# A change to a kernel

A Trainium2 kernel in raw Bass. Each change is traced through the code before it is run; then its result is given, and at the end why.

## The inputs

From the reference program:

~~~python
kernel_name = 'mk_gps_d1_gnn_r8_c06a70'
~~~

The reference program's inputs, by name, type and shape:

~~~text
x: float32 [6250, 512]
src: int32 [100000]
dst: int32 [100000]
L0_gnn_W_src: float32 [512, 512]
L0_gnn_b_src: float32 [512]
L0_gnn_W_dst: float32 [512, 512]
L0_gnn_b_dst: float32 [512]
L0_gnn_W_val: float32 [512, 512]
L0_gnn_b_val: float32 [512]
L0_gnn_attn_l: float32 [8, 64]
L0_gnn_attn_r: float32 [8, 64]
L0_mix_W_qkv: float32 [512, 1536]
L0_mix_random_matrix: float32 [64, 32]
L0_mix_W_out: float32 [512, 512]
L0_mix_b_out: float32 [512]
L0_ffn_Wr: float32 [512, 8]
L0_ffn_W1: float32 [8, 512, 256]
L0_ffn_W2: float32 [8, 256, 512]
~~~

## The kernel

This version passes the check below. Parts that the changes do not touch are left out, as marked.

~~~python
from contextlib import ExitStack
import numpy as np
import concourse.bass as bass
from concourse import mybir
F32 = mybir.dt.float32
F32R = mybir.dt.float32r
I32 = mybir.dt.int32
U16 = mybir.dt.uint16
U32 = mybir.dt.uint32
BF16 = mybir.dt.bfloat16
ALU = mybir.AluOpType
ACT = mybir.ActivationFunctionType
AX = mybir.AxisListType
ENGINE = mybir.EngineType
P = 128
N, D, E = 6250, 512, 100000
H, HF = 8, 64
HD = 32
X, XF = 8, 256
KC = D // P
NT = -(-N // P)
NP = NT * P
CH = 16
CJ = -(-E // (P * CH))
ET = CH * CJ
EP = ET * P
CL = CJ * P
ST = ET + NT - 1
BIG = 1.0e30
ROUND = 1.5 * 2.0 ** 23
NEG_SLOPE = 0.2
LN_EPS = 1e-5
U = 16
# ... lines 34 to 37 left out
SETUP_DMAS, WEIGHT_DMAS, EXPERT_DMAS = 9, 7, 7
RG = 7
NG = NT // RG
TOP = 2
CAP = NP
XT = (TOP * NP - X) // P + X
SPARE = 8
ROWS = X * CAP + SPARE * P
assert NT % RG == 0 and XT <= P and XT - (TOP * NP) // P <= SPARE and ROWS < 2 ** 16 and XT % 4 == 1
assert NT % 4 == 1 and ST % U == 0 and SG % 2 == 0 and U % (2 * V) == 0 and NT % 2 == 1
SEMAPHORES = (
    "dst_scan_in", "dst_stepped", "el_idx", "el_in0", "el_in1", "el_kept", "el_stored",
    "ends_stepped", "ends_tp", "er_carried", "er_got", "er_hot", "er_hot_t", "er_kept", "er_mm",
    "er_split", "er_summed", "er_tp", "experts_in", "fin_st0", "fin_st1", "fold_mm", "fold_out",
# ... lines 52 to 58 stand in the diff
    "pj_vout", "pj_x0", "pj_x1", "pj_xhi", "pj_xn", "pj_xt", "pw_hi", "pw_lo", "r_zeroed",
    "row_back", "row_in", "row_v", "sc_mm", "sc_out", "sc_tp", "sc_xn", "sc_xt", "scan_done",
    "scan_ends", "scan_v", "setup_in", "sm", "sm_diff", "st_agg", "st_eps", "st_inv", "st_seen",
    "st_x0", "st_x1", "st_x2", "st_x3", "step_idx", "step_mm", "step_pv", "tab_begun", "tab_d",
    "tab_k", "tab_mm", "tile_out", "tile_sum", "tp_el", "tp_el_out", "tp_m", "tp_m_out", "v_set",
    "w_hi", "w_lo", "weights_in", "wo_in", "pj_x2", "pj_x3")
GATHERED = 16 * (ST // U)
def quarter(j, n=NT, u=4):
    return 16 * ((n - 1 - j) // u + 1)
def chained(first, count, *users):
    done, table = count, {}
    for name, n in users:
        table[name] = (first, done)
        done += n
    return table
# ... lines 74 to 92 stand in the diff
    **chained("st_inv", NT, ("jn_inv", NT)),
    **chained("sc_xn", NT, ("jn_xn", NT)),
    **chained("st_seen", NT, ("jn_bn", NT)),
}
def turns(eng, body, n=NT, u=2, peeled=1):
    for t in range(u * peeled):
        body(t, t % u, t // u)
    with eng.Fori(peeled, n // u) as i:
        for j in range(u):
            body(i * u + j, j, i)
    for t in range(n // u * u, n):
        body(t, t % u, t // u)
def wait_past(eng, sem, t, lag):
    if not isinstance(t, int) or t >= lag:
        eng.wait_ge(sem, t + (1 - lag))
def not_last(t):
    return not (isinstance(t, int) and t == NT - 1)
def later(t, lag):
    return not isinstance(t, int) or t >= lag
def gps_layer(nc, x, src_cols, dst_cols, dst_rows, w_src, b_src, w_dst, b_dst, w_val, b_val, attn_l,
              attn_r, w_qk_t, w_v, r_mat, w_out, b_out, w_r, w_1, w_2, out):
    el_table = nc.dram_tensor("el_table", (NP, H), F32, kind="Internal").ap()
    v_table = nc.dram_tensor("v_table", (NP, D), F32, kind="Internal").ap()
# ... lines 116 to 124 stand in the diff
        def sb(name, shape, dt=F32):
            return ctx.enter_context(nc.sbuf_tensor(name, shape, dt))
        def sem(name):
            return ctx.enter_context(nc.semaphore(name))
        ident = sb("ident", [P, P])
        ident_b = sb("ident_b", [P, P], BF16)
        col_no = sb("col_no", [P, P])
        ones = sb("ones", [P, P])
        zeros = sb("zeros", [1, D], BF16)
        ends_of = sb("ends_of", [P, 2, ET], I32)
        ends_step = sb("ends_step", [P, 2, ST], I32)
# ... lines 136 to 139 left out
        k_tab = sb("k_tab", [1, ST], U16)
        d_tab = sb("d_tab", [1, ST], U16)
        keep_tab = sb("keep_tab", [1, ST], U16)
        turn_tab = sb("turn_tab", [1, ST], U16)
# ... lines 144 to 163 left out
        wr_at = 2 * KC * X * XF
# ... lines 165 to 169 left out
        xt_at = wr_at + KC * X
        rows_at = xt_at + 4 * D + 4 * XF
        w1_at, w2_at = ARENA - 2 * KC * X * XF, ARENA - KC * X * XF
        sb("rows_room", [P, w1_at - rows_at])
        w1_lo = [sb(f"w1_lo{c}", [P, X * XF], F32R) for c in range(KC)]
        w2_lo = [sb(f"w2_lo{c}", [P, X * D], F32R) for c in range(2)]
        def at(off, *shape, dt=None):
            n = int(np.prod(shape))
            assert off + n <= ARENA, (off, shape)
            v = arena[:, off:off + n]
            if dt is not None:
                v = v.bitcast(dt)
            if len(shape) == 2:
                v = v.rearrange("p (a b) -> p a b", a=shape[0])
            elif len(shape) == 3:
                v = v.rearrange("p (a b c) -> p a b c", a=shape[0], b=shape[1])
            return v
# ... lines 187 to 214 left out
        assert o <= ARENA, o
# ... lines 216 to 229 left out
        assert o <= 3 * CL + 4
# ... lines 231 to 240 left out
        assert o <= 2 * CL
        wr = at(wr_at, KC, X)
        w1 = at(w1_at, KC, X * XF)
        w2 = at(w2_at, 2, X * D)
        lg_xt = at(xt_at, 2, D)
# ... lines 246 to 264 stand in the diff
        thr = sb("thr", [P, 1])
        ag2 = sb("ag2", [P, 2, 2])
# ... lines 267 to 275 left out
        same = at(0, SG, H * (1 + G)).rearrange("p g (h i) -> p g h i", h=H)
        er_got = at(o, 2, H, 1 + G); o += 2 * H * (1 + G)
        er_run = at(o, 2, H, 1 + G); o += 2 * H * (1 + G)
        assert o <= xs_at
# ... lines 280 to 282 left out
        token_no = sb("token_no", [P, NT], I32)
# ... lines 284 to 289 left out
        sel = sb("sel", [P, 2, RG, X])
        first = sb("first", [P, 2, RG])
# ... lines 292 to 298 stand in the diff
        e_past = sb("e_past", [P, X])
# ... lines 300 to 308 stand in the diff
        er_flat = er_parts[:].rearrange("p t i h -> p (t i h)")
        e_er_flat = at(ph_a, (ET + NT) * H)
        e_el_flat = e_el.rearrange("p k h -> p (k h)")
        bank = [ctx.enter_context(nc.psum_tensor(f"bank{i}", [P, D], F32)) for i in range(7)]
# ... lines 313 to 317 left out
        def s(name):
            name = REUSED.get(name, (name, 0))[0]
            if name not in sems:
                sems[name] = sem(name)
            return sems[name]
        gathered = [s(f"rows_gathered{j}") for j in range(U)]
# ... lines 324 to 326 left out
        def apart(eng, sem_, value):
            if not isinstance(value, int):
                value = eng.to_reg(value)
                eng.wait_ge(s("p_set"), 1)
            eng.wait_ge(sem_, value)
        def past(name, value):
            return s(name), value + REUSED[name][1]
        def by_chunk(w):
            return w.rearrange("(c p) n -> p c n", p=P)
        def bcast(row_ap):
            return row_ap.broadcast_to([P, row_ap.shape[-1]])
        def by_part(w, n):
            return w[:].unsqueeze(1) if n == 1 else w[:]
        def looked_up(engine, table, t, n, top):
            return nc.values_load_multi_w_load_instructions(
                table[0:1, bass.ds(t, n)], engines=(engine,), min_val=0, max_val=top,
                skip_runtime_bounds_check_because="the tables count edge tiles and node tiles, whatever dst holds")[1]
        @block.sync
        def _(sp):
            for dst, src in ((ends_of[:, 0, :], src_cols), (ends_of[:, 1, :], dst_cols), (s_w, by_chunk(w_src)),
                             (s_w2, by_chunk(w_dst)), (s_al, bcast(attn_l)), (s_ar, bcast(attn_r)),
                             (s_bs, bcast(b_src)), (s_bd, bcast(b_dst)),
                             (s_last[0:NT - 1, :].bitcast(I32), dst_cols[P - 1:P, :].broadcast_to([NT - 1, ET]))):
                sp.dma_start(dst, src).then_inc(s("setup_in"), 16)
            def scores(t, j, r):
                wait_past(sp, s("sc_xn"), t, 4)
                sp.dma_start(x4[:, j, :], rows(x, t)).then_inc(s(f"st_x{j}"), 16)
            turns(sp, scores, NT, 4)
            sp.wait_ge(s("sc_out"), NT)
            sp.dma_start(el_table.rearrange("(t p) h -> p t h", p=P), el_er[:, :, 0:H]).then_inc(s("el_stored"), 16)
            def proj(t, j, r):
                wait_past(sp, s("pj_kv"), t, 4)
                sp.dma_start(xs[:, j, :], rows(x, t)).then_inc(s(f"pj_x{j}"), 16)
                if later(t, 1):
                    sp.wait_ge(s("pj_vout"), t)
                    sp.dma_start(rows(v_table, t - 1), vs[:, (j - 1) % 2, :]).then_inc(s(f"pj_st{(j - 1) % 2}"), 16)
            turns(sp, proj, NT, 4)
            sp.wait_ge(s("pj_vout"), NT)
            sp.dma_start(rows(v_table, NT - 1), vs[:, (NT - 1) % 2, :]).then_inc(s("pj_st0"), 16)
            sp.wait_ge(s("pj_q"), NT)
            sp.dma_start(wo, by_chunk(w_out)).then_inc(s("wo_in"), 16)
            def mix_store(t, j):
                sp.wait_ge(s("mx_out"), t + 1)
                sp.dma_start(rows(x_mix, t), xm[:, j, :]).then_inc(s(f"mx_st{j}"), 16)
            def mix(t, j, r):
                if later(t, 4):
                    sp.wait_ge(s(f"mx_st{j}"), r * 16)
                sp.dma_start(xm[:, j, :], rows(x, t)).then_inc(s(f"mx_x{j}"), 16)
                if later(t, 3):
                    mix_store(t - 3, (j + 1) % 4)
            turns(sp, mix, NT, 4)
            for t in range(NT - 3, NT):
                mix_store(t, t % 4)
            for c in range(CH):
                sp.dma_start(dst_scan[c * H:(c + 1) * H, :], dst_rows[c:c + 1, :].broadcast_to([H, CL]))\
                  .then_inc(s("dst_scan_in"), 16)
# ... lines 383 to 390 left out
                sp.dma_start(w2_by[:, c], w_2[:, c * P:(c + 1) * P, :].rearrange("e p n -> p e n")).then_inc(s("experts_in"), 16)
            sp.dma_start(wr, by_chunk(w_r)).then_inc(s("experts_in"), 16)
# ... lines 393 to 406 stand in the diff
                    sp.wait_ge(*past(f"xn_st{j}", 16 * (t // 4)))
                    sp.wait_ge(s("lg_tp"), t - 3)
                sp.dma_start(da[:, j, :], rows(agg, t)[:, 0:D]).then_inc(s(f"jn_a{j}"), 16)
                if t >= 4:
                    sp.wait_ge(*past(f"xm_st{j}", 16 * (t // 4)))
                sp.dma_start(dx[:, j, :], rows(x_mix, t)).then_inc(s(f"jn_b{j}"), 16)
# ... lines 413 to 416 left out
            sp.wait_ge(s("tok_put"), 16 * TOP * NT)
            sp.wait_ge(s("tabs_ready"), 1)
# ... lines 419 to 450 stand in the diff
            pool.memset(ident[:], 0.0).then_inc(s("p_set"), 1)
            pool.memset(ones[:], 1.0).then_inc(s("p_set"), 1)
            pool.memset(zeros[:], 0.0).then_inc(s("p_set"), 1)
            pool.wait_ge(s("p_set"), 1)
            pool.affine_select(out=ident[:], in_=ident[:], compare_op=ALU.not_equal, fill=1.0, base=0,
                               pattern=[[-1, P]], channel_multiplier=1).then_inc(s("p_set"), 1)
            pool.iota(col_no[:], [[1, P]], base=0, channel_multiplier=0, **kw).then_inc(s("p_set"), 1)
            pool.iota(thr[:], [[0, 1]], base=P, channel_multiplier=P, **kw).then_inc(s("p_set"), 1)
            pool.iota(p_no[:], [[0, 1]], base=0, channel_multiplier=1, **kw).then_inc(s("p_set"), 1)
            pool.iota(rank_w[:], [[-1, X]], base=X, channel_multiplier=0, **kw).then_inc(s("p_set"), 1)
            pool.iota(token_no[:], [[P, NT]], base=0, channel_multiplier=1).then_inc(s("p_set"), 1)
            pool.memset(ones_b[:], 1.0).then_inc(s("p_set"), 1)
            pool.iota(s_io, [[1, ST]], base=0, channel_multiplier=0, **kw).then_inc(s("p_set"), 1)
            pool.iota(real_row[:], [[P, NT]], base=0, channel_multiplier=1, **kw).then_inc(s("p_row"), 1)
            pool.wait_ge(s("p_row"), 1)
            pool.tensor_scalar(real_row[:], real_row[:], float(N), None, ALU.is_lt).then_inc(s("p_set"), 1)
            pool.memset(r_diag, 0.0).then_inc(s("r_zeroed"), 1)
            pool.memset(kvt_diag, 0.0).then_inc(s("p_set"), 1)
            pool.memset(ks_diag, 0.0).then_inc(s("p_set"), 1)
            pool.memset(power[:], -0.5).then_inc(s("p_row"), 1)
            pool.wait_ge(s("p_row"), 2)
            def deviation(t, slot, r):
                apart(pool, s("st_agg"), t + 1)
# ... lines 474 to 476 left out
            turns(pool, deviation)
            pool.wait_ge(s("setup_in"), SETUP_DMAS * 16)
            pool.wait_ge(s("el_stored"), 16)
            def keep(t, slot, r):
                pool.wait_ge(s(f"el_in{slot}"), (r + 1) * (16 * CH))
                pool.tensor_copy(e_el_flat[:, bass.ds(t * P, P)], got_el[:, slot].rearrange("p c h -> p (c h)"))\
                    .then_inc(s("el_kept"), 1)
            def gather(t, slot, r):
                wait_past(pool, s("el_kept"), t, 2)
                pool.tensor_copy(idx_el[:, slot, :], ends_of[:, 0, bass.ds(t * CH, CH)])\
                    .then_inc(s("el_idx"), 1)
                apart(pool, s("el_idx"), t + 1)
                for c in range(CH):
                    pool.indirect_dma_start(got_el[:, slot, c, :], None, el_table,
                                            bass.IndirectOffsetOnAxis(ap=idx_el[:, slot, c:c + 1], axis=0))\
                        .then_inc(s(f"el_in{slot}"), 16)
                if later(t, 1):
                    keep(t - 1, 1 - slot, (r - 1 if slot == 0 else r))
            turns(pool, gather, CJ)
# ... lines 496 to 500 left out
            def values(t, j, r):
                if j % 8 == 0:
                    wait_past(pool, s("step_pv"), t, 9)
                    pool.tensor_copy(idx[:, j:j + 8], ends_step[:, 0, bass.ds(t, 8)]).then_inc(s("step_idx"), 1)
                    apart(pool, s("step_idx"), r * (U // 8) + (j // 8 + 1))
                if later(t, U):
                    apart(pool, s("step_pv"), t + (1 - U))
                pool.indirect_dma_start(vg[:, j, :], None, v_table,
                                        bass.IndirectOffsetOnAxis(ap=idx[:, j:j + 1], axis=0))\
# ... lines 510 to 522 stand in the diff
                if t >= 2:
                    pool.wait_ge(*past("jn_xn", t - 1))
                v = ag2[:, t % 2, 1:2]
                pool.tensor_scalar(v, v, LN_EPS, None, ALU.add).then_inc(s("jn_eps"), 1)
                pool.wait_ge(*past("jn_eps", t + 1))
                pool.tensor_tensor(v, v, power[:], ALU.pow).then_inc(s("jn_inv"), 1)
                if t >= LAG:
                    put_tokens(t - LAG)
            for t in range(NT - LAG, NT):
# ... lines 532 to 554 stand in the diff
            for dst, src in ((r_diag[0:HF, 0:HD], r_mat), (r_diag[HF:P, HD:2 * HD], r_mat),
                             (s_wqt, by_chunk(w_qk_t)), (wv, by_chunk(w_val)), (wmv, by_chunk(w_v)),
                             (bv_all, bcast(b_val)), (bo_all[:], bcast(b_out))):
                act.dma_start(dst, src).then_inc(s("weights_in"), 16)
# ... lines 559 to 565 left out
            turns(act, scores)
# ... lines 567 to 577 left out
            def keep_q(t):
                act.wait_ge(s("pj_kv"), t + 1)
                act.activation(q_feat[:, :, bass.ds(t * P, P)], bank[5][:, 0:2 * P].rearrange("p (c t) -> p c t", c=2),
                               ACT.Copy).then_inc(s("pj_qf"), 1)
            def proj(t, slot, r):
                if later(t, 1):
# ... lines 584 to 588 left out
            def edge_ends(t):
                for i, k in enumerate(looked_up(ENGINE.Activation, k_tab, t * U, U, ET - 1)):
                    last = act.activation(ends_step[:, :, bass.ds(t * U + i, 1)], ends_of[:, :, bass.ds(k, 1)], ACT.Copy)
                last.then_inc(s("ends_stepped"), 1)
            act.wait_ge(s("tab_d"), 4)
            act.wait_ge(s("setup_in"), SETUP_DMAS * 16)
            proj_hi(0, 0)
            turns(act, proj)
# ... lines 597 to 647 left out
            def finish(t, slot, r):
# ... lines 649 to 655 left out
                act.activation(den_all[:, bass.ds(t * H, H)], fin[:, slot, D:D + H], ACT.Copy).then_inc(s("den_all"), 1)
                act.dma_start(rows(agg, t), fin[:, slot, :]).then_inc(s(f"fin_st{slot}"), 16)
            turns(act, finish)
# ... lines 659 to 670 left out
            def divided(t):
                j = t % 4
                act.wait_ge(*past(f"jn_a{j}", 16 * (t // 4 + 1)))
                for h in range(H):
                    cols = slice(h * HF, (h + 1) * HF)
                    last = act.activation(da[:, j, cols], da[:, j, cols], ACT.Copy, scale=den_all[:, t * H + h:t * H + h + 1])
# ... lines 677 to 694 left out
            def x_hi(t, slot):
                act.wait_ge(s("e_tp"), t + 1)
                wait_past(act, s("e_hmm"), t, 2)
                act.activation(xt_hi[:, slot, :], bank[slot][:], ACT.Copy).then_inc(s("e_xhi"), 1)
            def expert(t, slot, r):
                act.wait_ge(s("e_hmm"), t + 1)
                wait_past(act, s("e_htp"), t, 2)
                act.activation(hs[:, slot, :], bank[2 + slot][:, 0:XF], ACT.Gelu).then_inc(s("e_gelu"), 1)
                if not (isinstance(t, int) and t == XT - 1):
                    x_hi(t + 1, 1 - slot)
                act.wait_ge(s("e_htp"), t + 1)
                wait_past(act, s("e_ymm"), t, 2)
                act.activation(ht_hi[:, slot, :], bank[4][:, 0:XF], ACT.Copy).then_inc(s("e_hhi"), 1)
            act.wait_ge(s("lg_mm"), NT)
            x_hi(0, 0)
            turns(act, expert, XT)
        @block.vector
        def _(dve):
# ... lines 713 to 718 stand in the diff
            dve.tensor_copy(s_last[0:R_, :], s_last[0:R_, :].bitcast(I32)).then_inc(s("v_set"), 1)
            dve.wait_ge(s("v_set"), 1)
            dve.tensor_scalar(s_d[0:R_, 0:ET], s_last[0:R_, :], thr[0:R_, :], None, ALU.is_lt).then_inc(s("v_set"), 1)
            dve.wait_ge(s("v_set"), 2)
            dve.tensor_reduce(small[0:R_, 0:1], s_d[0:R_, 0:ET], AX.X, ALU.add).then_inc(s("v_set"), 1)
            dve.wait_ge(s("v_set"), 3)
            dve.scalar_tensor_tensor(small[0:R_, 1:2], thr[0:R_, :], 1.0 / P, small[0:R_, 0:1], ALU.mult, ALU.add)\
                .then_inc(s("v_set"), 1)
            dve.wait_ge(s("v_set"), 4)
            dve.tensor_scalar(s_cnt[0:R_, :], s_io[0:R_, :], small[0:R_, 1:2], None, ALU.is_ge).then_inc(s("tab_begun"), 1)
            n = 0
            for w, a, b, lo in ((s_w, s_al, s_bs, 0), (s_w2, s_ar, s_bd, H)):
                for c in range(KC):
                    dve.tensor_tensor(s_tmp[:, c, :], w[:, c, :], a, ALU.mult).then_inc(s("fold_v"), 1)
                n += KC
                dve.wait_ge(s("fold_v"), n)
                dve.tensor_reduce(wlr[:, :, lo:lo + H], s_tmp.rearrange("p c (h f) -> p c h f", f=HF), AX.X, ALU.add)\
# ... lines 736 to 738 left out
                dve.tensor_tensor(s_tmp[:, 0, :], b, a, ALU.mult).then_inc(s("fold_v"), 1)
                n += 1
                dve.wait_ge(s("fold_v"), n)
                dve.tensor_reduce(blr[:, lo:lo + H], s_tmp[:, 0, :].rearrange("p (h f) -> p h f", f=HF), AX.X, ALU.add)\
# ... lines 743 to 746 left out
            dve.tensor_scalar(d128[:, 0:ST // 2], bank[4][:, 0:ST // 2], float(P), None, ALU.mult)
            dve.tensor_scalar(d128[:, ST // 2:], bank[5][:, 0:ST // 2], float(P), None, ALU.mult)
# ... lines 749 to 757 left out
            dve.tensor_scalar(c_row, k_row, 1.0 / CJ, 0.5 / CJ - 0.5, ALU.mult, ALU.add).then_inc(s("tab_k"), 1)
            dve.wait_ge(s("tab_k"), 2)
            dve.tensor_scalar(c_row, c_row, ROUND, -ROUND, ALU.add, ALU.add).then_inc(s("tab_k"), 1)
            dve.tensor_scalar(k_row, k_row, float(CH), None, ALU.mult).then_inc(s("tab_k"), 1)
            dve.wait_ge(s("tab_k"), 4)
            dve.scalar_tensor_tensor(k_row, c_row, float(1 - CH * CJ), k_row, ALU.mult, ALU.add).then_inc(s("tab_k"), 1)
# ... lines 764 to 768 left out
            dve.scalar_tensor_tensor(c_row, s_d[0:1, 0:ST], float(ET), k_row, ALU.add, ALU.subtract).then_inc(s("tab_k"), 1)
            dve.wait_ge(s("tab_k"), 6)
            dve.tensor_tensor(c_row, c_row, s_cnt[0:1, :], ALU.mult).then_inc(s("tab_k"), 1)
# ... lines 772 to 787 left out
            def score_out(t, slot):
                dve.wait_ge(s("sc_mm"), t + 1)
                dve.tensor_tensor(el_er_flat[:, bass.ds(t * 2 * H, 2 * H)], bank[2 + slot][:, 0:2 * H], blr, ALU.add).then_inc(s("sc_out"), 1)
            def scores(t, j, r):
                dve.wait_ge(s(f"st_x{j}"), (r + 1) * 16)
# ... lines 793 to 805 left out
            dve.wait_ge(s("weights_in"), WEIGHT_DMAS * 16)
# ... lines 807 to 871 left out
            def mix(t, j, r):
                slot = j % 2
                dve.wait_ge(s(f"mx_x{j}"), (r + 1) * 16)
# ... lines 875 to 878 left out
                wait_past(dve, s("mx_mm"), t, 2)
                dve.tensor_tensor(qn[slot], q_feat[:, :, bass.ds(t * P, P)],
                                  norm[slot].rearrange("p (c t) -> p c t", c=2), ALU.mult).then_inc(s("mx_qn"), 1)
                if later(t, 1):
                    mix_out(t - 1, (j - 1) % 4, (r if j else r - 1))
            def mix_out(t, j, r):
                dve.wait_ge(s("mx_b"), t + 1)
                dve.wait_ge(s("mx_mm"), t + 1)
# ... lines 887 to 894 left out
            dve.tensor_tensor(same[:, :, :, 2:], by_group[:, :, :, 1:].broadcast_to([P, SG, H, G - 1]),
                              by_group[:, :, :, :G - 1].broadcast_to([P, SG, H, G - 1]), ALU.is_gt).then_inc(s("v_set"), 1)
# ... lines 897 to 901 left out
            def er_sum(g, slot):
                dve.wait_ge(s("er_mm"), g + 1)
                dve.tensor_reduce(er_got[:, slot, :, 1:], bank[slot][:, 0:G * 3 * H].rearrange("p (g i h) -> p h g i", g=G, i=3),
                                  AX.X, ALU.add).then_inc(s("er_got"), 1)
# ... lines 906 to 912 left out
                dve.tensor_tensor_scan(er_run[:, slot].rearrange("p h i -> p (h i)"), same_flat[:, bass.ds(g * n, n)],
                                       er_got[:, slot].rearrange("p h i -> p (h i)"), 0.0, ALU.mult, ALU.add).then_inc(s("er_summed"), 1)
# ... lines 915 to 924 left out
            dve.wait_ge(s("dst_scan_in"), 16 * CH)
# ... lines 926 to 946 left out
            def link(ins):
                nonlocal n
                n += 1
                ins.then_inc(s("row_v"), 1)
                dve.wait_ge(s("row_v"), n)
# ... lines 952 to 989 left out
            dve.scalar_tensor_tensor(e_el, e_el, NEG_SLOPE, e_el, ALU.mult, ALU.max).then_inc(s("sm"), 1)
# ... lines 991 to 993 left out
            dve.scalar_tensor_tensor(e_m, e_m, NEG_SLOPE, e_m, ALU.mult, ALU.max).then_inc(s("sm"), 1)
# ... lines 995 to 998 left out
            def step(t, j, r):
# ... lines 1000 to 1009 left out
                dve.tensor_tensor(pv[:, b, 0:D].rearrange("p (h f) -> p h f", h=H),
                                  vg[:, j, :].rearrange("p (h f) -> p h f", h=H),
                                  e_el_flat[:, bass.ds(k * H, H)].unsqueeze(2).broadcast_to([P, H, HF]),
                                  ALU.mult).then_inc(s("step_pv"), 1)
            turns(dve, step, ST, U)
# ... lines 1015 to 1020 left out
            def join(t):
                j = t % 4
                dve.wait_ge(s("jn_m"), t + 1)
                dve.wait_ge(*past(f"jn_b{j}", 16 * (t // 4 + 1)))
                dve.tensor_tensor(dx[:, j, :], da[:, j, :], dx[:, j, :], ALU.add).then_inc(s("jn_x"), 1)
                dve.wait_ge(s("jn_x"), t + 1)
                dve.bn_stats(bn[:], dx[:, j, :]).then_inc(s("jn_bn"), 1)
                dve.wait_ge(*past("jn_bn", t + 1))
                dve.bn_aggr(ag2[:, t % 2, :], bn[:]).then_inc(s("jn_ag"), 1)
            def normal(t):
                j = t % 4
                dve.wait_ge(*past("jn_inv", t + 1))
                dve.tensor_scalar(da[:, j, :], dx[:, j, :], ag2[:, t % 2, 0:1], ag2[:, t % 2, 1:2], ALU.subtract, ALU.mult)\
                    .then_inc(s("jn_xn"), 1)
            links = 1
            def link(ins):
                nonlocal links
                links += 1
                ins.then_inc(s("rt_link"), 1)
                dve.wait_ge(s("rt_link"), links)
            def over(v, n):
                return v.unsqueeze(2).broadcast_to([P, RG, n])
            def route(g):
                logits = bank[2 + g % 2][:, 0:RG * X].rearrange("p (t e) -> p t e", e=X)
                dve.wait_ge(s("lg_mm"), (g + 1) * RG)
                link(dve.tensor_reduce(lmax[:], logits, AX.X, ALU.max))
                dve.tensor_tensor(pr[:], logits, over(lmax[:], X), ALU.subtract).then_inc(s("rt_sub"), 1)
                dve.wait_ge(s("rt_exp"), g + 1)
                link(dve.tensor_reduce(psum_[:], pr[:], AX.X, ALU.add))
                link(dve.reciprocal(psum_[:], psum_[:]))
                link(dve.tensor_tensor(pr[:], pr[:], over(psum_[:], X), ALU.mult))
                for k in range(TOP):
                    gate = gates[:, g * RG:(g + 1) * RG, k]
                    link(dve.tensor_reduce(gate, pr[:], AX.X, ALU.max))
                    link(dve.tensor_tensor(sel[:, k], pr[:], over(gate, X), ALU.is_equal))
                    link(dve.tensor_tensor(sel[:, k], sel[:, k], rank_w[:].unsqueeze(1).broadcast_to([P, RG, X]), ALU.mult))
                    link(dve.tensor_reduce(first[:, k], sel[:, k], AX.X, ALU.max))
                    link(dve.tensor_tensor(sel[:, k], sel[:, k], over(first[:, k], X), ALU.is_equal))
                    if k == 0:
                        link(dve.scalar_tensor_tensor(pr[:], sel[:, 0], -2.0, pr[:], ALU.mult, ALU.add))
                dve.tensor_tensor(chosen[:], sel[:, 0], sel[:, 1], ALU.add).then_inc(s("rt_mask"), 1)
                dve.wait_ge(s("rt_rank"), g + 1)
                link(dve.tensor_tensor(place[:], bank[4][:, 0:RG * X].rearrange("p (t e) -> p t e", e=X),
                                       taken[:].unsqueeze(1).broadcast_to([P, RG, X]), ALU.add))
                link(dve.tensor_tensor(taken[:], taken[:], bank[5][:, 0:X], ALU.add))
                for k in range(TOP):
                    link(dve.tensor_tensor(sel[:, k], sel[:, k], place[:], ALU.mult))
# ... lines 1068 to 1073 stand in the diff
            dve.wait_ge(s("experts_in"), EXPERT_DMAS * 16)
            for t in range(NT):
                join(t)
# ... lines 1077 to 1082 left out
            normal(NT - 1)
            route(NG - 1)
            link(dve.scalar_tensor_tensor(e_tiles[:], col_no[:, 0:X], -float(CAP), taken[:], ALU.mult, ALU.add))
# ... lines 1086 to 1093 stand in the diff
            link(dve.tensor_reduce(e_cols[:, 2:3], e_past[:], AX.X, ALU.add))
            link(dve.tensor_tensor(e_cols[:, 3:4], p_no[:], e_cols[:, 2:3], ALU.subtract))
            link(dve.tensor_scalar(e_cols[:, 3:4], e_cols[:, 3:4], float(P), None, ALU.mult))
            link(dve.scalar_tensor_tensor(e_cols[:, 1:2], e_cols[:, 0:1], float(CAP), e_cols[:, 3:4], ALU.mult, ALU.add))
            dve.tensor_scalar_min(e_cols[:, 0:1], e_cols[:, 0:1], float(X - 1)).then_inc(s("tab_cols"), 1)
            dve.wait_ge(s("tab_rows"), 1)
            link(dve.tensor_copy(x_tab[:], bank[5][0:1, 0:P]))
            dve.tensor_copy(row_tab[:], bank[5][0:1, P:2 * P]).then_inc(s("tabs_ready"), 1)
            def x_lo(t, slot):
                dve.wait_ge(s("e_xhi"), t + 1)
                dve.tensor_tensor(xt_lo[:, slot, :], bank[slot][:], xt_hi[:, slot, :].bitcast(F32), ALU.subtract)\
                    .then_inc(s("e_xt"), 1)
# ... lines 1106 to 1143 stand in the diff
                n = len(pairs)
                for i, (a, b) in enumerate(pairs):
                    last = pe.matmul(dst, a, b, start=(opened and i == 0), stop=(closed and i == n - 1))
                return last
            def transposed(dst, src, n=KC):
                for c in range(n):
                    last = pe.transpose(dst[:, c * P:(c + 1) * P], src[:, c * P:(c + 1) * P], ident[:])
# ... lines 1151 to 1159 left out
            pe.wait_ge(s("weights_in"), WEIGHT_DMAS * 16)
# ... lines 1161 to 1171 left out
            def scores(t, slot, r):
# ... lines 1173 to 1175 left out
                if later(t, 1):
                    score(t - 1, 1 - slot)
            turns(pe, scores, peeled=2)
# ... lines 1179 to 1182 left out
            def projected(dst, slot, hi, lo, t, n):
                if not later(t, 1):
                    pe.wait_ge(s("pw_lo"), n)
                return split_product(dst, [(*x_chunk(slot, c), hi[:, c, :], lo[:, c, :]) for c in range(KC)])
            def kv(t, j):
# ... lines 1188 to 1191 left out
                opened, closed = not later(t, 1), not not_last(t)
# ... lines 1193 to 1196 left out
                for c in range(2):
                    last = product(ks_sum[:, c:c + 1], [(kf[:, c * P:(c + 1) * P], real_row[:, bass.ds(t, 1)])], False, False)
# ... lines 1199 to 1229 left out
            pe.wait_ge(s("wo_in"), 16)
# ... lines 1231 to 1234 left out
            def mixed(t, slot):
                pe.wait_ge(s("mx_qn"), t + 1)
                wait_past(pe, s("mx_out"), t, 2)
                product(bank[2 + slot][:], [(qn[slot][:, c, :], g_mat[:, c, :]) for c in range(2)]).then_inc(s("mx_mm"), 1)
# ... lines 1239 to 1281 left out
            pe.transpose(bank[5][0:1, 0:P], edge_first[:, 3:4], ident[:]).then_inc(s("ends_tp"), 1)
# ... lines 1283 to 1286 left out
            for g in range(-(-CJ // 4)):
                if g >= 4:
                    pe.wait_ge(s("tp_m_out"), g - 3)
                for i in range(min(4, CJ - 4 * g)):
                    last = pe.transpose(bank[g % 4][:, i * P:(i + 1) * P], t_el[:, (4 * g + i) * P:(4 * g + i + 1) * P], ident[:])
# ... lines 1292 to 1298 left out
            def step(t, j, r):
                if j % V == 0:
                    ends[:] = looked_up(ENGINE.PE, turn_tab, t, V, NT)
# ... lines 1302 to 1312 left out
            turns(pe, step, ST, U)
# ... lines 1314 to 1321 left out
            def ranks(g):
# ... lines 1323 to 1327 left out
                for i in range(RG - 1):
                    n = RG - 1 - i
                    pe.matmul(by_tile[:, i + 1:, :], ones_b[:], chosen[:, i:i + 1, :].broadcast_to([P, n, X]), start=False, stop=(n == 1))
# ... lines 1331 to 1333 left out
            for t in range(NT):
                pe.wait_ge(*past("jn_xn", t + 1))
                if t >= 2:
                    pe.wait_ge(s("lg_xt"), t - 1)
                transposed(bank[t % 2], da[:, t % 4, :]).then_inc(s("lg_tp"), 1)
# ... lines 1339 to 1342 left out
            logits(NT - 1)
            ranks(NG - 1)
            pe.wait_ge(s("rt_pos"), NG)
            pe.wait_ge(s("tab_cols"), 1)
            for i in range(2):
                last = pe.transpose(bank[5][0:1, i * P:(i + 1) * P], e_cols[:, i:i + 1], ident[:])
            last.then_inc(s("tab_rows"), 1)
            pe.wait_ge(s("tabs_ready"), 1)
            pe.wait_ge(s("w_lo"), 8)
            def e_turned(t, j, r):
                pe.wait_ge(*past(f"eg_in{j}", r * 16 + 16))
                wait_past(pe, s("e_xt"), t, 2)
                transposed(bank[j % 2], xg[:, j, :]).then_inc(s("e_tp"), 1)
            def e_hidden(t, slot, x):
                pe.wait_ge(s("e_xt"), t + 1)
                wait_past(pe, s("e_gelu"), t, 2)
                cols = bass.ds(x * XF, XF)
# ... lines 1360 to 1362 left out
            def e_summed(t, slot, x):
                pe.wait_ge(s("e_ht"), t + 1)
                wait_past(pe, s("e_out"), t, 2)
                cols = bass.ds(x * D, D)
                split_product(bank[5 + slot][:],
                              [(ht_hi[:, slot, c * P:(c + 1) * P], ht_lo[:, slot, c * P:(c + 1) * P],
                                w2_hi[c][:, cols], w2_lo[c][:, cols]) for c in range(2)]).then_inc(s("e_ymm"), 1)
            def expert(t, j, r):
                slot = j % 2
                if later(t, 1):
                    before, x = looked_up(ENGINE.PE, x_tab, t - 1, 2, X - 1)
                else:
                    x, = looked_up(ENGINE.PE, x_tab, t, 1, X - 1)
                e_hidden(t, slot, x)
                if not (isinstance(t, int) and t == XT - 1):
                    e_turned(t + 1, (j + 1) % 4, (r if j < 3 else r + 1))
                if later(t, 1):
                    e_summed(t - 1, 1 - slot, before)
                pe.wait_ge(s("e_gelu"), t + 1)
                wait_past(pe, s("e_ht"), t, 1)
                transposed(bank[4], hs[:, slot, :], 2).then_inc(s("e_htp"), 1)
            e_turned(0, 0, 0)
# ... lines 1385 to 1391 stand in the diff
    from concourse import mybir as _mybir
    from concourse.bass_utils import run_bass_kernel_spmd as _run
# ... lines 1394 to 1397 left out
    a = {k: _np.ascontiguousarray(v) for k, v in inputs.items()}
    def columns(edges):
        return edges.reshape(CH, CJ, P).transpose(2, 1, 0).reshape(P, ET)
    src = padded(a["src"], EP)
    dst = _np.full((EP,), 2 * NP, a["dst"].dtype)
    dst[:E] = a["dst"]
    w_qkv = a["L0_mix_W_qkv"]
    laid = {
        "x": padded(a["x"], NP),
        "src_cols": columns(src), "dst_cols": columns(dst), "dst_rows": dst.reshape(CH, CL),
# ... lines 1408 to 1418 left out
    for name, v in laid.items():
        v = _np.ascontiguousarray(v)
        arrays[f"in_{name}"] = v
        args[name] = nc.dram_tensor(f"in_{name}", v.shape, _mybir.dt.from_np(v.dtype), kind="ExternalInput").ap()
    args["out"] = nc.dram_tensor("out_0", _OUT, _mybir.dt.float32, kind="ExternalOutput").ap()
# ... lines 1424 to 1426 left out
~~~

## The check

Each version is built for the chip and then run in the instruction-level simulator with its race detector on. The run must end, and the outputs must be finite and agree with the reference within bounds. A version can fail by a data race, a semaphore race, a deadlock, NaN or inf, wrong values, a read of memory that it has not written, or a refusal by the build. The simulator fills memory that was never written with NaN and refuses most reads of bytes that still belong to an earlier tile.

## Change 1, to the kernel above

~~~diff
--- before.py
+++ after.py
@@ -52,7 +52,7 @@
     "fold_v", "g_in", "g_mm", "g_out", "ident_ready", "jn_m", "den_all", "jn_x",
     "lg_mm", "lg_tp", "lg_xt", "rt_link", "rt_sub", "rt_exp", "rt_mask", "rt_rank",
     "rt_pos", "tok_put", "tab_cols", "tab_rows", "tabs_ready", "e_tp", "e_xhi", "e_xt", "e_hmm",
-    "e_gelu", "e_htp", "e_hhi", "e_ht", "e_ymm", "e_out", "c_half", "y_slots", "c_out", "mx_mm",
+    "e_gelu", "e_htp", "e_hhi", "e_ht", "e_ymm", "e_out", "mx_mm",
     "mx_n1", "mx_n2", "mx_norm", "mx_out", "mx_qn", "mx_b", "mx_st0", "mx_st1", "mx_st2", "mx_st3",
     "mx_x0", "mx_x1", "mx_x2", "mx_x3", "p_ready", "p_row", "p_set", "pen_ready", "pj_kexp",
     "pj_kf", "pj_kmin", "pj_kv", "pj_tt", "pj_q", "pj_qf", "pj_st0", "pj_st1", "pj_tp", "pj_v",
@@ -74,19 +74,14 @@
 REUSED = {
     **{k: v for j in range(4) for k, v in {
         **chained(f"rows_gathered{j}", GATHERED, (f"eg_in{j}", quarter(j, XT))),
-        **chained(f"st_x{j}", quarter(j), (f"jn_a{j}", quarter(j)), (f"cx_in{j}", quarter(j))),
-        **chained(f"mx_x{j}", quarter(j), (f"jn_b{j}", quarter(j)), (f"out_st{j}", quarter(j))),
+        **chained(f"st_x{j}", quarter(j), (f"jn_a{j}", quarter(j))),
+        **chained(f"mx_x{j}", quarter(j), (f"jn_b{j}", quarter(j))),
         **chained(f"mx_st{j}", quarter(j), (f"xm_st{j}", quarter(j)), (f"ei_in{j}", quarter(j, XT, 8))),
         **chained(f"pj_x{j}", quarter(j), (f"xn_st{j}", quarter(j)), (f"ei_in{4 + j}", quarter(4 + j, XT, 8))),
     }.items()},
-    **chained("rows_gathered4", GATHERED, ("cy_in0", 0)),
-    **chained("rows_gathered5", GATHERED, ("cy_in1", 0)),
-    **chained("rows_gathered6", GATHERED, ("cy_in2", 0)),
-    **chained("setup_in", 16 * SETUP_DMAS, ("ey_st0", 0)),
-    **chained("weights_in", 16 * WEIGHT_DMAS, ("ey_st1", 0)),
-    **chained("dst_scan_in", 16 * CH, ("ey_st2", 0)),
-    **chained("wo_in", 16, ("ey_st3", 0)),
-    **chained("p_row", 2, ("tok_zero", 1)),
+    **chained("rows_gathered4", GATHERED, ("put", 16 * XT)),
+    **chained("wo_in", 16, ("spare_in", 32)),
+    **chained("p_row", 2, ("tok_zero", 4)),
     **chained("el_stored", 16, ("tok_cleared", 16)),
     **chained("st_agg", NT, ("jn_ag", NT)),
     **chained("st_eps", NT, ("jn_eps", NT)),
@@ -116,9 +111,8 @@
     x_mix = nc.dram_tensor("x_mix", (NP, D), F32, kind="Internal").ap()
     agg = nc.dram_tensor("agg", (NP, D + H), F32, kind="Internal").ap()
     x_mid = nc.dram_tensor("x_mid", (NP, D), F32, kind="Internal").ap()
-    xn_table = nc.dram_tensor("xn_table", (NP, D), F32, kind="Internal").ap()
-    token_of = nc.dram_tensor("token_of", (ROWS, 1), I32, kind="Internal").ap()
-    y_table = nc.dram_tensor("y_table", (XT * P, D), F32, kind="Internal").ap()
+    xn_table = nc.dram_tensor("xn_table", (NP + P, D), F32, kind="Internal").ap()
+    token_of = nc.dram_tensor("token_of", (ROWS, 2), I32, kind="Internal").ap()
     def rows(dram, t):
         return dram[bass.ds(t * P, P), :]
     with ExitStack() as ctx:
@@ -246,19 +240,13 @@
         o = rows_at
         da = at(o, 4, D); o += 4 * D
         dx = at(o, 4, D); o += 4 * D
-        no_token = at(o, ROWS // P, dt=I32); o += ROWS // P
+        no_token = at(o, ROWS // P, 2, dt=I32); o += 2 * (ROWS // P)
         assert o <= w1_at
         o = rows_at
         xg = at(o, 4, D); o += 4 * D
         ys = at(o, 4, D); o += 4 * D
         hs = at(o, 2, XF); o += 2 * XF
         assert o <= w1_at
-        o = 0
-        cy = at(o, 6, D); o += 6 * D
-        cx = at(o, 4, D); o += 4 * D
-        assert o <= wr_at
-        later_e = at(rows_at, NT * TOP, X - 1)
-        slots = at(rows_at + NT * TOP * (X - 1), NT * TOP)
         idx = sb("idx", [P, U], I32)
         idx_el = sb("idx_el", [P, 2, CH], I32)
         got_el = sb("got_el", [P, 2, CH, H])
@@ -292,7 +280,8 @@
         chosen = sb("chosen", [P, RG, X], BF16)
         place = sb("place", [P, RG, X])
         taken = sb("taken", [P, X])
-        gates = sb("gates", [P, NT, TOP])
+        record = sb("record", [P, NT, TOP, 2], I32)
+        gates = record[:].bitcast(F32)[:, :, :, 1]
         slot_of = sb("slot_of", [P, NT, TOP], I32)
         e_tiles = sb("e_tiles", [P, X])
         e_cum = sb("e_cum", [P, X])
@@ -300,9 +289,8 @@
         e_cols = sb("e_cols", [P, 6])
         x_tab = sb("x_tab", [1, P], U16)
         row_tab = sb("row_tab", [1, P], U16)
-        e_idx = sb("e_idx", [P, 8], I32)
-        e_start = sb("e_start", [P, X - 1])
-        e_shift = sb("e_shift", [P, X - 1])
+        e_idx = sb("e_idx", [P, 8, 2], I32)
+        e_gate = e_idx[:].bitcast(F32)
         e_m = at(2 * CL + 2, ET, H)
         dst_scan = at(2 * CL + 2, CL, dt=I32)
         el_er_flat = el_er[:].rearrange("p t a -> p (t a)")
@@ -393,14 +381,18 @@
             sp.wait_ge(s("fin_st0"), 16 * (NT // 2 + 1))
             sp.wait_ge(s("fin_st1"), 16 * (NT // 2))
             sp.wait_ge(s("step_mm"), ST)
-            sp.wait_ge(*past("tok_zero", 1))
-            sp.dma_start(token_of.rearrange("(p n) o -> p (n o)", p=P), no_token).then_inc(s("tok_cleared"), 16)
+            sp.wait_ge(*past("tok_zero", 4))
+            sp.dma_start(token_of.rearrange("(p n) o -> p n o", p=P), no_token).then_inc(s("tok_cleared"), 16)
             def joined(t):
                 j = t % 4
                 sp.wait_ge(s("jn_x"), t + 1)
-                sp.dma_start(rows(x_mid, t), dx[:, j, :]).then_inc(s(f"xm_st{j}"), 16)
+                sp.dma_start(rows(out, t), dx[:, j, :]).then_inc(s(f"xm_st{j}"), 16)
                 sp.wait_ge(*past("jn_xn", t + 1))
                 sp.dma_start(rows(xn_table, t), da[:, j, :]).then_inc(s(f"xn_st{j}"), 16)
+                if t == 0:
+                    sp.dma_start(rows(out, NT), dx[:, j, :]).then_inc(s("spare_in"), 16)
+                    sp.dma_start(rows(xn_table, NT), da[:, j, :]).then_inc(s("spare_in"), 16)
+                    sp.wait_ge(*past("spare_in", 32))
             for t in range(NT):
                 j = t % 4
                 if t >= 4:
@@ -419,32 +411,13 @@
             for j in range(4):
                 sp.wait_ge(*past(f"xn_st{j}", quarter(j)))
                 sp.wait_ge(*past(f"xm_st{j}", quarter(j)))
-            def y_store(t, j):
-                sp.wait_ge(s("e_out"), t + 1)
-                sp.dma_start(rows(y_table, t), ys[:, j, :]).then_inc(s(f"ey_st{j}"), 16)
             def experts(t, j, r):
-                wait_past(sp, s("e_tp"), t, 8)
+                if later(t, 8):
+                    sp.wait_ge(*past("put", t * 16 + (16 - 8 * 16)))
                 row_, = looked_up(ENGINE.SP, row_tab, t, 1, ROWS - P)
-                sp.dma_start(e_idx[:, j:j + 1], token_of[bass.ds(row_, P), :]).then_inc(s(f"ei_in{j}"), 16)
-                if later(t, 8):
-                    y_store(t - 8, j % 4)
+                sp.dma_start(e_idx[:, j, :], token_of[bass.ds(row_, P), :]).then_inc(s(f"ei_in{j}"), 16)
             turns(sp, experts, XT, 8)
-            for t in range(XT - 8, XT):
-                y_store(t, t % 4)
-            sp.wait_ge(s("e_ymm"), XT)
-            for t in range(NT):
-                j = t % 4
-                if t >= 4:
-                    sp.wait_ge(*past(f"out_st{j}", 16 * (t // 4)))
-                sp.dma_start(cx[:, j, :], rows(x_mid, t)).then_inc(s(f"cx_in{j}"), 16)
-                if t >= 2:
-                    sp.wait_ge(s("c_out"), t - 1)
-                    sp.dma_start(rows(out, t - 2), cx[:, (t - 2) % 4, :]).then_inc(s(f"out_st{(t - 2) % 4}"), 16)
-            for t in range(NT - 2, NT):
-                sp.wait_ge(s("c_out"), t + 1)
-                sp.dma_start(rows(out, t), cx[:, t % 4, :]).then_inc(s(f"out_st{t % 4}"), 16)
-            for j in range(4):
-                sp.wait_ge(*past(f"out_st{j}", quarter(j)))
+            sp.wait_ge(*past("put", 16 * XT))
         @block.gpsimd
         def _(pool):
             kw = dict(allow_small_or_imprecise_dtypes=True)
@@ -510,13 +483,13 @@
                     .then_inc(gathered[j], 16)
             turns(pool, values, ST, U)
             pool.wait_ge(s("step_pv"), ST)
-            pool.memset(no_token, 0).then_inc(s("tok_zero"), 1)
+            pool.iota(no_token[:, :, 0], [[1, ROWS // P]], base=0, channel_multiplier=ROWS // P % P).then_inc(s("tok_zero"), 1)
             pool.wait_ge(*past("tok_cleared", 16))
             def put_tokens(t):
                 pool.wait_ge(s("rt_pos"), t // RG + 1)
                 for k in range(TOP):
                     pool.indirect_dma_start(token_of, bass.IndirectOffsetOnAxis(ap=slot_of[:, t, k:k + 1], axis=0),
-                                            token_no[:, t:t + 1], None).then_inc(s("tok_put"), 16)
+                                            record[:, t, k, :], None).then_inc(s("tok_put"), 16)
             LAG = RG + 4
             for t in range(NT):
                 pool.wait_ge(*past("jn_ag", t + 1))
@@ -532,23 +505,28 @@
                 put_tokens(t)
             for j in range(4):
                 pool.wait_ge(*past(f"xn_st{j}", quarter(j)))
+                pool.wait_ge(*past(f"xm_st{j}", quarter(j)))
+            pool.wait_ge(*past("spare_in", 32))
+            pool.wait_ge(s("tabs_ready"), 1)
             def fetch(t, j, r):
                 apart(pool, *past(f"ei_in{j}", r * 16 + 16))
                 if later(t, 4):
                     apart(pool, s("e_tp"), t - 3)
                 pool.indirect_dma_start(xg[:, j % 4, :], None, xn_table,
-                                        bass.IndirectOffsetOnAxis(ap=e_idx[:, j:j + 1], axis=0)).then_inc(s(f"eg_in{j % 4}"), 16)
-            turns(pool, fetch, XT, 8)
-            pool.wait_ge(s("y_slots"), 1)
-            for j in range(4):
-                pool.wait_ge(*past(f"ey_st{j}", 16 * ((XT - 1 - j) // 4 + 1)))
-            for t in range(NT):
-                j = t % 3
-                if t >= 3:
-                    pool.wait_ge(s("c_out"), t - 2)
-                for k in range(TOP):
-                    pool.indirect_dma_start(cy[:, j * TOP + k, :], None, y_table,
-                                            bass.IndirectOffsetOnAxis(ap=slot_of[:, t, k:k + 1], axis=0)).then_inc(s(f"cy_in{j}"), 16)
+                                        bass.IndirectOffsetOnAxis(ap=e_idx[:, j, 0:1], axis=0)).then_inc(s(f"eg_in{j % 4}"), 16)
+            def put(t, j):
+                pool.wait_ge(s("e_out"), t + 1)
+                if later(t, 1):
+                    apart(pool, *past("put", t * 16))
+                pool.indirect_dma_start(out, bass.IndirectOffsetOnAxis(ap=e_idx[:, j, 0:1], axis=0),
+                                        ys[:, j % 4, :], None, compute_op=ALU.add).then_inc(s("put"), 16)
+            def expert(t, j, r):
+                fetch(t, j, r)
+                if later(t, 4):
+                    put(t - 4, (j - 4) % 8)
+            turns(pool, expert, XT, 8)
+            for t in range(XT - 4, XT):
+                put(t, t % 8)
         @block.scalar
         def _(act):
             act.wait_ge(s("r_zeroed"), 1)
@@ -713,6 +691,7 @@
             dve.wait_ge(s("p_set"), 14)
             dve.tensor_copy(ident_b[:], ident[:]).then_inc(s("ident_ready"), 1)
             dve.tensor_scalar(tri[:], col_no[:], p_no[:], None, ALU.is_gt)
+            dve.tensor_copy(record[:, :, :, 0], token_no[:].unsqueeze(2).broadcast_to([P, NT, TOP]))
             dve.tensor_scalar(taken[:], col_no[:, 0:X], float(CAP), None, ALU.mult).then_inc(s("rt_link"), 1)
             dve.wait_ge(s("setup_in"), SETUP_DMAS * 16)
             R_ = NT - 1
@@ -1068,6 +1047,11 @@
                 link(dve.tensor_reduce(first[:], sel[:], AX.X, ALU.add))
                 dve.tensor_copy(slot_of[:, g * RG:(g + 1) * RG, :].rearrange("p t k -> p k t"), first[:]).then_inc(s("rt_pos"), 1)
                 dve.wait_ge(s("rt_pos"), g + 1)
+            dve.wait_ge(*past("tok_zero", 1))
+            dve.tensor_scalar(no_token[:, :, 0], no_token[:, :, 0], P - 1, None, ALU.bitwise_and).then_inc(s("tok_zero"), 1)
+            dve.wait_ge(*past("tok_zero", 2))
+            dve.tensor_scalar(no_token[:, :, 0], no_token[:, :, 0], NP, None, ALU.add).then_inc(s("tok_zero"), 1)
+            dve.memset(no_token[:, :, 1], 0).then_inc(s("tok_zero"), 1)
             dve.wait_ge(s("den_all"), NT)
             link(dve.tensor_scalar_max(den_all[:], den_all[:], 1e-16))
             dve.reciprocal(den_all[:], den_all[:]).then_inc(s("den_all"), 1)
@@ -1086,8 +1070,6 @@
             link(dve.tensor_scalar(e_tiles[:], e_tiles[:], 1.0 / P, (P - 1) / P - 0.5 + 1 / 512, ALU.mult, ALU.add))
             link(dve.tensor_scalar(e_tiles[:], e_tiles[:], ROUND, -ROUND, ALU.add, ALU.add))
             link(dve.tensor_tensor_scan(e_cum[:], ones[:, 0:X], e_tiles[:], 0.0, ALU.mult, ALU.add))
-            link(dve.tensor_scalar(e_shift[:], e_tiles[:, 0:X - 1], float(P), -float(CAP), ALU.mult, ALU.add))
-            link(dve.tensor_scalar(e_start[:], col_no[:, 1:X], float(CAP), None, ALU.mult))
             link(dve.tensor_scalar(e_past[:], e_cum[:], p_no[:], None, ALU.is_le))
             link(dve.tensor_reduce(e_cols[:, 0:1], e_past[:], AX.X, ALU.add))
             link(dve.tensor_tensor(e_past[:], e_past[:], e_tiles[:], ALU.mult))
@@ -1106,38 +1088,20 @@
             def y_out(t, j, r):
                 dve.wait_ge(s("e_ymm"), t + 1)
                 if later(t, 4):
-                    dve.wait_ge(*past(f"ey_st{j}", r * 16))
-                dve.tensor_copy(ys[:, j, :], bank[5 + j % 2][:]).then_inc(s("e_out"), 1)
+                    dve.wait_ge(*past("put", t * 16 + (16 - 4 * 16)))
+                dve.tensor_scalar(ys[:, j % 4, :], bank[5 + j % 2][:], e_gate[:, j, 1:2], None, ALU.mult).then_inc(s("e_out"), 1)
             def expert(t, j, r):
                 slot = j % 2
                 if not (isinstance(t, int) and t == XT - 1):
                     x_lo(t + 1, 1 - slot)
                 if later(t, 1):
-                    y_out(t - 1, (j - 1) % 4, (r if j else r - 1))
+                    y_out(t - 1, (j - 1) % 8, (r if j else r - 1))
                 dve.wait_ge(s("e_hhi"), t + 1)
                 dve.tensor_tensor(ht_lo[:, slot, :], bank[4][:, 0:XF], ht_hi[:, slot, :].bitcast(F32), ALU.subtract)\
                     .then_inc(s("e_ht"), 1)
             x_lo(0, 0)
-            turns(dve, expert, XT, 4)
-            y_out(XT - 1, (XT - 1) % 4, (XT - 1) // 4)
-            slot_flat = slot_of[:].rearrange("p t k -> p (t k)")
-            dve.wait_ge(s("e_ymm"), XT)
-            for j in range(4):
-                dve.wait_ge(*past(f"ey_st{j}", 16 * ((XT - 1 - j) // 4 + 1)))
-            by_slot = slot_flat.unsqueeze(2).broadcast_to([P, NT * TOP, X - 1])
-            link(dve.tensor_tensor(later_e, by_slot, e_start[:].unsqueeze(1).broadcast_to([P, NT * TOP, X - 1]), ALU.is_ge))
-            link(dve.tensor_tensor(later_e, later_e, e_shift[:].unsqueeze(1).broadcast_to([P, NT * TOP, X - 1]), ALU.mult))
-            link(dve.tensor_reduce(slots, later_e, AX.X, ALU.add))
-            dve.tensor_tensor(slot_flat, slot_flat, slots, ALU.add).then_inc(s("y_slots"), 1)
-            for t in range(NT):
-                i, j = t % 4, t % 3
-                dve.wait_ge(*past(f"cx_in{i}", 16 * (t // 4 + 1)))
-                dve.wait_ge(*past(f"cy_in{j}", 16 * TOP * (t // 3 + 1)))
-                dve.scalar_tensor_tensor(cx[:, i, :], cy[:, j * TOP, :], gates[:, t, 0:1], cx[:, i, :], ALU.mult, ALU.add)\
-                    .then_inc(s("c_half"), 1)
-                dve.wait_ge(s("c_half"), t + 1)
-                dve.scalar_tensor_tensor(cx[:, i, :], cy[:, j * TOP + 1, :], gates[:, t, 1:2], cx[:, i, :], ALU.mult, ALU.add)\
-                    .then_inc(s("c_out"), 1)
+            turns(dve, expert, XT, 8)
+            y_out(XT - 1, (XT - 1) % 8, (XT - 1) // 8)
         @block.tensor
         def _(pe):
             def product(dst, pairs, opened=True, closed=True):
@@ -1385,7 +1349,7 @@
             turns(pe, expert, XT, 4)
             x, = looked_up(ENGINE.PE, x_tab, XT - 1, 1, X - 1)
             e_summed(XT - 1, (XT - 1) % 2, x)
-_OUT = (NP, D)
+_OUT = (NP + P, D)
 def kernel(**inputs):
     import numpy as _np
     import concourse.bacc as _bacc
~~~

### Trace

**Step 1. Inventory.**
- Names: `c_half`, `y_slots` and `c_out` go. In `REUSED`, `cx_in`, `out_st`, `cy_in` and `ey_st` go. `put` reuses `rows_gathered4`, `spare_in` reuses `wo_in`, and `tok_zero` now counts to 4.
- DRAM: `xn_table` gains P rows and `token_of` a second column. `y_table` goes, and `out` becomes (NP + P, D).
- Arena: `no_token` doubles. `cy`, `cx`, `later_e` and `slots` go.
- SBUF: `record` [P,49,2,2] replaces `gates`, which is now a view. `e_idx` doubles with view `e_gate`. `e_start` and `e_shift` go.
- SP: three-dimensional clear; joined rows go to `out`; spare rows are stored; index loads wait on `put`; the combine copies go.
- Pool: iota fill, `record` scatter, new waits, and accumulate scatter `put`.
- DVE: copy into `record`, `no_token` arithmetic, scaled `y_out`, turns of 8, combine removed.

**Step 2. Constants.** NT = 49, NP = CAP = 6272, XT = (12544 - 8)//128 + 8 = 105, ROWS = 50176 + 1024 = 51200, ROWS//P = 400. 105 = 13·8 + 1, so turns of 8 peel t = 0..7, loop t = 8..103, and leave t = 104 at j = 0. ST = 832 and GATHERED = 16·52 = 832.

**Step 3. Are the filler tokens distinct in a tile?** The iota gives n + 16p, since 400 % 128 = 16, with maximum 399 + 2032 = 2431. After `bitwise_and` 127 this equals (400p + n) mod 128, the DRAM row number mod 128. Any 128 consecutive rows therefore get 128 different values, and adding NP gives 6272..6399, inside both enlarged tables. Real tokens in one expert tile are distinct because the two choices are different experts. CAP is a multiple of 128, so a tile does not straddle experts. The skill's DMA page warns that repeated scatter indices in one DMA lose additions; this layout has none.

**Step 4. `tok_zero`.** Base is 2. Pool's iota makes 3; DVE waits `past("tok_zero", 1)` = 3, the mask makes 4, DVE waits 4, the add makes 5 and the memset 6. SP waits `past("tok_zero", 4)` = 6. Each wait has only one possible set of increments. The iota follows `step_pv` ST, already issued by DVE, so no cycle forms. Integer add values stay below 2^24. The skill says bit-vector immediates are raw patterns; how the builder encodes the Python int 127 is not printed.

**Step 5. Space of `no_token`.** It spans rows_at + 4096 to + 4896, where the passing expert layout reached + 4608. `assert o <= w1_at` guards the end, but ARENA is left out. The previous owner of the extra 400 words is also in omitted lines. This remains an unseen residue, not a finding. SBUF growth is 392 + 32 - 56 = 368 bytes.

**Step 6. `record`.** Column 0 is copied from `token_no` after `p_set` 14; counting Pool's increments gives 14, with `token_no` among them. Column 1 is the `gate` output of `tensor_reduce`, an fp32 view of the same bytes. Pool reads both after `rt_pos`, incremented by a later DVE instruction whose chain includes `link` waits. The `record` copy itself carries no increment, but the following `taken` instruction does, and many waited DVE instructions stand between it and `rt_pos`. The int32 copy stays exact for tokens below 6272.

**Step 7. Clearing and scattering `token_of`.** Pool waits `tok_cleared` before `put_tokens`, and SP waits all 16·2·49 `tok_put` before reading. Both sides are I32 with 8-byte rows, so gate bits pass without a cast. Unused slots hold gate bits 0, which read as 0.0.

**Step 8. Spare rows.** At t = 0 `joined` has waited `jn_x` 1 and `jn_xn` 1, so dx[0] and da[0] are written. Two DMAs add 32 to `wo_in` at base 16, and SP waits 48 before going on. The t = 4 reload of those slots is therefore later. Rows 6272..6399 of both tables are finite, and spare products are y·0. PE's old wait for `wo_in` 16 lies well before.

**Step 9. `out` before accumulation.** Could a `put` meet a row store in flight? Pool waits `xn_st`, `xm_st` for each j, and `spare_in` before any expert. SP issues `ei_in` on those semaphores only after its own full `xm_st` and `xn_st` waits, so later increments cannot satisfy the old thresholds early.

**Step 10. Index ring.** At t = 8 SP waits put ≥ 8·16 - 112 = 16 (plus 832), meaning put 0 landed. Put 0 followed `e_out` 1, so DVE's read of `e_gate[:, 0]` and the fetch through slot 0 are over. At t = 56 the threshold is 784, puts 0..48. At t = 104 it is 1552, puts 0..96, and slot 0 last belonged to t = 96. DVE has no wait of its own on `ei_in`; does it read early? `e_ymm` t+1 follows PE's `eg_in` wait, which follows Pool's `ei_in` wait, so no.

**Step 11. `ys` and `xg` rings.** `y_out(t)` for t ≥ 4 waits put ≥ 16(t - 3), so put t-4, the last reader of ys[t % 4], has landed. In turns of 8, j % 4 and j % 2 still equal t % 4 and t % 2, so `bank[5 + j % 2]` matches PE. `fetch(t)` waits `e_tp` t-3, so transpose t-4 has read xg. The final `y_out(104, 0, 13)` uses the correct slot.

**Step 12. Put order.** `put(t)` waits 16t, so every earlier accumulate landed before the next. The skill warns that overlapping accumulates lose writes; this serialises them. Pool at t = 4 puts 0; in the loop j = 0 uses slot 4; t = 104 puts 100 with slot 4, and the tail puts 101..104 with slots 5, 6, 7, 0. The total is 105, matching SP's final wait 16·105.

**Step 13. Can it lock?** Put t-4 needs `e_out` t-3. That `y_out` sits in DVE's expert t-3 behind `x_lo(t-2)`, which needs fetch t-2, already issued. It also needs put t-8, issued four trips before. Fetch t needs index load t, which needs put t-8, likewise earlier. The fetch wait on `e_tp` t-3 needs transpose t-4, reached in PE's expert t-5 using fetches up to t-4. At t = 7, put 3 needs fetches up to 5. No cycle appears. The added `tabs_ready` wait depends on DVE and PE work following token placement, not on later Pool work.

**Step 14. Operands and values.** `y_out` is a DVE `tensor_scalar` from PSUM into SBUF with an fp32 [P,1] pointer, which is legal. The accumulating scatter is on GpSimd, as the skill requires. `out` collects the residual plus both gated terms; only rounding order changes. Removed waits `ey_st`, `c_out` and `y_slots` went with their printed users; the omitted host lines that trim the result are not visible.

**Step 15. Weighing.** The riskiest new access is the read-modify-write of `out`. It is closed by `apart(pool, *past("put", t * 16))` and the `xm_st` and `spare_in` waits. What remains is the wider `no_token` over unseen arena neighbours and the builder's handling of the mask. The forecast is that it passes.

Verdict before the run: it passes the check (chance of passing: 77 in 100).

### Result

The version passed the check. It also gave the right result on a Trainium2 chip.

## Why change 1 passed

A near version failed with a data race:

~~~text
RaceCondition: Single-core race (core 0)
READ(out_0) without proper synchronization with prior op WRITE(out_0) that updates rows_gathered6 to 1248, but this READ only waited on rows_gathered6 >= 1232. Both are SDMA packets (numbered per (queue, engine) ring, over the whole run, in the order their producers registered them): prior is packet #1921 on SWDGE queue 0 (qPoolDynamic) engine 0; current is packet #1922 on SWDGE queue 0 (qPoolDynamic) engine 0: same ring (engine 0), but no packet from #1921 up to (not including) #1922 carries DMB, and a bit on the later packet itself orders nothing before it. Remedy: DMB on the earlier packet  [cut]
[cut]
~~~

From that version to this one (the hunks that bear on the fault; 4 others are left out):

~~~diff
--- before.py
+++ after.py
@@ -80,5 +80,5 @@
         **chained(f"pj_x{j}", quarter(j), (f"xn_st{j}", quarter(j)), (f"ei_in{4 + j}", quarter(4 + j, XT, 8))),
     }.items()},
-    **{k: v for j in range(4) for k, v in chained(f"rows_gathered{4 + j}", GATHERED, (f"put{j}", quarter(j, XT))).items()},
+    **chained("rows_gathered4", GATHERED, ("put", 16 * XT)),
     **chained("wo_in", 16, ("spare_in", 32)),
     **chained("p_row", 2, ("tok_zero", 4)),
@@ -519,9 +517,8 @@
             def put(t, j):
                 pool.wait_ge(s("e_out"), t + 1)
-                for i, v in enumerate(looked_up(ENGINE.Pool, put_tab, t * 4, 4, GATHERED + 16 * XT)):
-                    pool.wait_ge(s("p_set"), 1)
-                    pool.wait_ge(s(f"put{i}"), v)
+                if later(t, 1):
+                    apart(pool, *past("put", t * 16))
                 pool.indirect_dma_start(out, bass.IndirectOffsetOnAxis(ap=e_idx[:, j, 0:1], axis=0),
-                                        ys[:, j % 4, :], None, compute_op=ALU.add).then_inc(s(f"put{j % 4}"), 16)
+                                        ys[:, j % 4, :], None, compute_op=ALU.add).then_inc(s("put"), 16)
             def expert(t, j, r):
                 fetch(t, j, r)
@@ -1081,12 +1078,7 @@
             link(dve.tensor_scalar(e_cols[:, 3:4], e_cols[:, 3:4], float(P), None, ALU.mult))
             link(dve.scalar_tensor_tensor(e_cols[:, 1:2], e_cols[:, 0:1], float(CAP), e_cols[:, 3:4], ALU.mult, ALU.add))
-            for j in range(4):
-                link(dve.tensor_scalar(e_cols[:, 4 + j:5 + j], e_cols[:, 2:3], 0.25, (3 - j) / 4 - 3 / 8, ALU.mult, ALU.add))
-            link(dve.tensor_scalar(e_cols[:, 4:8], e_cols[:, 4:8], ROUND, -ROUND, ALU.add, ALU.add))
-            link(dve.tensor_scalar(e_cols[:, 4:8], e_cols[:, 4:8], 16.0, float(GATHERED), ALU.mult, ALU.add))
             dve.tensor_scalar_min(e_cols[:, 0:1], e_cols[:, 0:1], float(X - 1)).then_inc(s("tab_cols"), 1)
             dve.wait_ge(s("tab_rows"), 1)
             link(dve.tensor_copy(x_tab[:], bank[5][0:1, 0:P]))
-            link(dve.tensor_copy(put_tab[:].rearrange("o (t j) -> o j t", j=4), bank[6][0:1, :].rearrange("o (j t) -> o j t", j=4)))
             dve.tensor_copy(row_tab[:], bank[5][0:1, P:2 * P]).then_inc(s("tabs_ready"), 1)
             def x_lo(t, slot):
~~~

The easiest place to break is the accumulate scatter into `out`. It reads a row and writes it later, and the DMA skill page says that a write landing in between is lost, even from the same ring. Different tiles do name the same rows: a token goes to two experts, and all filler entries share rows 6272 to 6399. This version holds because `apart(pool, *past("put", t * 16))` makes put t wait until all t earlier puts have landed.

The near version waited on four semaphores with thresholds from `put_tab`. These came from `e_cols[:, 2:3]`, the number of tiles before the current expert, so tiles of one expert could overlap. That is safe for real tokens. Past the last used tile, though, every tile counts as one group, while each holds the same 128 filler rows.

The message fits this. `rows_gathered6` was `put2` with base 832. 1248 is its 26th put, t = 102, and the reader waited only for 25, up to t = 98. The adjacent packets #1921 and #1922 are likely puts 102 and 103. Floor((c + 1) / 4) = 25 allows c from 99 to 102. If earlier overlaps had disjoint rows, c = 102 is likely, making both tiles spare. The message does not name the tiles or rows. The rule comes from the message and the skill page.

The trace in hindsight. The forecast was right. Step 12 decided it: the wait on 16t puts every accumulate after all earlier ones, with 105 puts matching the final 16·105. Step 3 correctly limits its claim to one tile; fillers repeat across tiles, which is why step 12 is needed. The recounts hold: 832 for the base, 16, 784 and 1552 for the index ring, and slots 5, 6, 7, 0 in the tail. Step 5 rested on left-out arena lines and step 4 left the encoding of the mask open; step 14 could not see the host trimming. The passing check and the right result on the chip show no fault from these in the tested run.

To carry over. When scatter-accumulates into one tensor may overlap, check that row sets are distinct between every two DMAs in flight, padding and spare tiles included, and not only inside one DMA. Otherwise each must wait for the completion of the earlier ones.
